# A change to a kernel

A Trainium2 kernel in raw Bass. Each change is traced through the code before it is run; then its result is given, and at the end why.

## The inputs

From the reference program:

~~~python
kernel_name = 'mk_perceiver_d2_seqx_r8_b15bf7'
~~~

The reference program's inputs, by name, type and shape:

~~~text
x: float32 [1, 64, 128]
ctx_1024: float32 [1, 6272, 128]
L0_xattn_Wq: float32 [128, 128]
L0_xattn_bq: float32 [128]
L0_xattn_Wk: float32 [128, 128]
L0_xattn_bk: float32 [128]
L0_xattn_Wv: float32 [128, 128]
L0_xattn_bv: float32 [128]
L0_xattn_Wo: float32 [128, 128]
L0_xattn_bo: float32 [128]
L0_attn_Wq: float32 [16, 64, 128]
L0_attn_bq: float32 [16, 64]
L0_attn_Wk: float32 [16, 64, 128]
L0_attn_bk: float32 [16, 64]
L0_attn_Wv: float32 [16, 64, 128]
L0_attn_bv: float32 [16, 64]
L0_attn_proj: float32 [1024, 128]
L0_ffn_router_w: float32 [128, 8]
L0_ffn_w1: float32 [8, 128, 128]
L0_ffn_w2: float32 [8, 128, 128]
L0_ffn_shared_gate_up: float32 [128, 256]
L0_ffn_shared_down: float32 [128, 128]
L0_ffn_shared_gate_w: float32 [128, 1]
L1_xattn_Wq: float32 [128, 128]
L1_xattn_bq: float32 [128]
L1_xattn_Wk: float32 [128, 128]
L1_xattn_bk: float32 [128]
L1_xattn_Wv: float32 [128, 128]
L1_xattn_bv: float32 [128]
L1_xattn_Wp: float32 [128, 128]
L1_xattn_bp: float32 [128]
L1_xattn_q_gamma: float32 [8]
L1_xattn_q_beta: float32 [8]
L1_xattn_k_gamma: float32 [8]
L1_xattn_k_beta: float32 [8]
L1_attn_qkv_w: float32 [384, 128]
L1_attn_qkv_b: float32 [384]
L1_attn_proj_w: float32 [128, 128]
L1_attn_proj_b: float32 [128]
L1_ffn_gate_w: float32 [128, 32]
L1_ffn_shared_gate_w: float32 [128, 256]
L1_ffn_shared_up_w: float32 [128, 256]
L1_ffn_shared_down_w: float32 [256, 128]
L1_ffn_routed_gate_w: float32 [32, 128, 256]
L1_ffn_routed_up_w: float32 [32, 128, 256]
L1_ffn_routed_down_w: float32 [32, 256, 128]
~~~

## The kernel

This version passes the check below. Parts that the changes do not touch are left out, as marked.

~~~python
from contextlib import ExitStack
import numpy as np
import concourse.bass as bass
from concourse import mybir
F32 = mybir.dt.float32
F32R = mybir.dt.float32r
U32 = mybir.dt.uint32
ALU = mybir.AluOpType
ACT = mybir.ActivationFunctionType
AX = mybir.AxisListType.X
P = 128
T = 64
D = 128
S = 6272
H = 16
DH = D // H
NG = 4
HG = H // NG
GC = HG * DH
GQ = HG * T
NT = S // P
BT = 4
NB = -(-NT // BT)
CW = BT * P
AUG = DH + 1
SH = 16
SD = 64
NP_ = SH // 2
E0, E1 = 8, 32
F0, F1 = 128, 256
EW = 3 * F1
EPS = 1e-5
XSCALE = DH ** -0.5
QROWS = 3 * GC
COPIES = P // GC
KC = [(0, 2), (2, 4), (4, 7), (7, 10), (10, NB)]
CTX_PIECES = [0, 512, 1536, 3072, 4608, S]
KEYS_AHEAD = 6
KEY_COPIES = (0, 1, 0)
SHIFT_ROWS = (3, 7)
STEPS_OF_GROUP = [[0]] + [[b, b + 1] for b in range(1, NB, 2)]
PROBS = 3
SCORE_BANKS = 3
ACC = 3
def halves(i):
    return [(t, min(t + 2, tiles(i))) for t in range(0, tiles(i), 2)]
def half_no(G, i, h=0):
    return G * HALVES + 2 * i + h
def slot_list():
    out = [("max", 1, 0), ("shift", 0, 0)]
    for g in range(1, NG):
        out += [("max", g, k) for k in range(1, NB)]
        if g + 1 < NG:
            out += [("max", g + 1, 0)]
        out += [("shift", g, 0)]
    return out
SLOTS = slot_list()
EARLY_SLOTS = 2
def slots_of_steps():
    out, at, blocks = [], EARLY_SLOTS, 0
    for g in range(NG):
        for step in STEPS_OF_GROUP:
            blocks += len(step)
            ahead = EARLY_SLOTS + 1 + -(-(NB + 1) * blocks // NB)
            upto = min(len(SLOTS) - (blocks < (NG - 1) * NB), ahead)
            out.append(list(range(at, upto)))
            at = upto
    assert at == len(SLOTS)
    return out
STEP_SLOTS = slots_of_steps()
READS_OF_LAYER = NB + len(SLOTS)
def uses_before(l):
    return l * READS_OF_LAYER + NB
STEPS = 2 * (NB + 1)
DONE = {"out": 4, "ln1": 6, "qk": 10, "v": 14, "probs": 16, "z": 16, "ln2": 18, "ffn": 24, "h": STEPS, "ln3": STEPS}
ACT_DONE = {"ln1": 4, "v": 10, "exp": 10, "ln2": 16, "ffn": 18, "ln3": STEPS}
HI_DONE = {"scores": 3, "z": 5, "h": 9, "y": 11}
def v_schedule(c):
    return range(c // 2 + 2, c // 2 + 3) if c in (-4, -2) else range(max(2, c + 2), min(NB, c + 3))
def v_bank(l, c):
    return 2 + c % 2 if l == 0 else c % 4
def width(c):
    return min(CW, S - c * CW)
def tiles(i):
    return min(BT, NT - i * BT)
HALVES = sum(len(halves(i)) for i in range(NB))
HE_CHUNKS = [(0, 2), (2, 8), (8, 16), (16, 24), (24, E1)]
FIRST = [("wk0", P, D), ("bk0", P, 1)]
EARLY = [("wv0", P, D), ("wq0x3", P, NG * QROWS), ("bq0x3", QROWS, NG), ("wo0", P, D)]
LATE = [("wqa", P, SH * SD), ("wka", P, SH * SD), ("wva", P, SH * SD), ("proja", P, NP_ * D),
        ("bqa", P, NP_), ("bka", P, NP_), ("bva", P, SH),
        ("w1", P, (E0 + 2) * F0), ("w2", P, E0 * D), ("sdown0", P, D), ("router0", P, E0 + 1)]
CONST = [("ident", P, P), ("avg", P, P), ("sel", P, 2 * AUG), ("fold", P, T), ("hmask", QROWS, HG),
         ("headmask", P, H), ("causal", P, T), ("iota", P, E1), ("cos", T, DH), ("sin", T, DH),
         ("qgb", QROWS, 2), ("kgb", P, 2), ("x", T, D)]
ROWS = [("bv0", T, D), ("bo0", T, D), ("bv1", T, D), ("bp1", T, D), ("bproj1", T, D), ("bqkv1", T, 3 * D)]
# ... lines 97 to 99 left out
PACKS = {"first": FIRST, "early": EARLY, "late": LATE, "const": CONST, "rows": ROWS, "small1": SMALL1, "raw1": RAW1, "tail1": TAIL1}
def words(pack):
    return sum(w for _, _, w in PACKS[pack])
NEAR = (3 * S - words("tail1")) // EW
assert (E1 - NEAR) * EW <= words("first") + words("early") + words("late")
def perceiver(nc, ctxT, packs, experts, out):
    with ExitStack() as ctx:
        def sb(name, shape, dt=F32):
            return ctx.enter_context(nc.sbuf_tensor(name, shape, dt))
        def sem(name):
            return ctx.enter_context(nc.semaphore(name))
        ps = ctx.enter_context(nc.psum_tensor("ps", [P, 8, 512], F32))
        arena = sb("arena", [P, 3 * S])
        ctx_sb, khi, klo = arena[:, 0:S], arena[:, S:2 * S], arena[:, 2 * S:3 * S]
        kst = sb("kst", [P, 2, S], F32R)
        qst = sb("qst", [P, NG, GQ], F32R)
        vaug = sb("vaug", [P, NT, H, AUG])
        prob = sb("prob", [P, PROBS, BT * GQ])
# ... lines 118 to 124 left out
        spread = sb("spread", [P, P])
# ... lines 126 to 134 left out
        mx = sb("mx", [P, 2, NB])
        mneg = sb("mneg", [P, 2])
        mhl = sb("mhl", [P, 2, GC])
# ... lines 138 to 143 left out
        view = {}
# ... lines 145 to 153 left out
        ident = view["ident"]
        yT = yT2[:, 0:T]
# ... lines 156 to 158 left out
        q_a, q_b, q_d, q_n = (scratch[:, k * GQ:(k + 1) * GQ] for k in range(4))
# ... lines 160 to 163 left out
        SL = (E0 + 2) // 2
# ... lines 165 to 170 left out
        def expert(e):
            return arena[:, e * EW:(e + 1) * EW] if e < NEAR else w0[:, (e - NEAR) * EW:(e - NEAR + 1) * EW]
# ... lines 173 to 188 left out
        max_made = sem("max_made")
        max_read = sem("max_read")
        shift_cols = sem("shift_cols")
        shift_ready = sem("shift_ready")
        scores_done = sem("scores_done")
        exp_done = sem("exp_done")
# ... lines 195 to 206 left out
        def nth(tag):
            return int(tag[2:]) + 1
        def ev(name):
            if name not in once:
                once[name] = sem(name)
            return once[name]
        block = ctx.enter_context(nc.Block())
        @block.sync
        def _(sp):
            def load(pack):
                t, at = base[pack]
                rmax = max(r for _, r, _ in PACKS[pack])
                sp.dma_start(t[0:rmax, at:at + words(pack)], packs[pack][0:rmax, :]).then_inc(in_pack[pack], 16)
            def stack(l, g, k):
                G = NG * l + g
                b0, b1 = KC[k]
                a, b = b0 * CW, min(b1 * CW, S)
                sp.wait_ge(k_split, l * NB + min(b1, NB))
                if G >= 2:
                    sp.wait_ge(scores_done, half_no(G - 2, 0) + min(2 * b1, HALVES))
                else:
                    sp.wait_ge(ones_set, G + 1)
                for c, low in enumerate(KEY_COPIES):
                    sp.dma_start(kst[c:P:COPIES, G % 2, a:b].bitcast(F32),
                                 (klo if low else khi)[g * GC:(g + 1) * GC, a:b]).then_inc(in_stack[G % 2][k], 16)
            def load_experts(i, e0, e1):
                t, at = (arena, e0 * EW) if e0 < NEAR else (w0, (e0 - NEAR) * EW)
                sp.dma_start(t[:, at:at + (e1 - e0) * EW], experts[:, e0 * EW:e1 * EW]).then_inc(in_exp[i], 16)
            def ctx_piece(i):
                a, b = CTX_PIECES[i], CTX_PIECES[i + 1]
                sp.dma_start(ctx_sb[:, a:b], ctxT[:, a:b]).then_inc(in_ctx[i], 16)
            load("first")
            for i in range(len(in_ctx)):
# ... lines 240 to 276 left out
        def _(pool):
            cols = kst[:, 0, :].bitcast(F32)
            nc.gpsimd.memset(cols[:, 0:2 * S // 3], 1.0)
            pool.wait_ge(ln_y, 1)
            nc.gpsimd.memset(cols[:, 2 * S // 3:S], 1.0).then_inc(ones_set, 1)
            pool.wait_ge(ones_set, 1)
            nc.gpsimd.memset(vaug[:, :, :, DH], 1.0).then_inc(v_ones, 1)
            pool.wait_ge(v_ones, 1)
            pool.wait_ge(q_ready, 1)
            nc.gpsimd.memset(kst[:, 1, :].bitcast(F32), 1.0).then_inc(ones_set, 1)
            pool.wait_ge(ones_set, 2)
            pool.wait_ge(av_done, NG * NB)
            nc.gpsimd.memset(flat[:, 0:1024], 0.0).then_inc(ev("qbd_zero"), 1)
            pool.wait_ge(ev("qbd_zero"), 1)
            nc.gpsimd.memset(qst[0:GC, :, :].bitcast(F32), 0.0).then_inc(ev("shift_zero"), 1)
            pool.wait_ge(ev("shift_zero"), 1)
            for c in range(NB):
                a, b = c * CW, c * CW + width(c)
                pool.wait_ge(k_rstd, c + 1)
                nc.gpsimd.tensor_tensor(klo[:, a:b], klo[:, a:b], khi[:, a:b], ALU.mult).then_inc(k_scaled, 1)
        @block.scalar
        def _(act):
            n = [0]
            def link(ins):
                n[0] += 1
                ins.then_inc(act_step, 1)
                act.wait_ge(act_step, n[0])
            act.dma_start(consts[:, :], packs["const"]).then_inc(in_pack["const"], 16)
            nc.scalar.preload_act_table_set("natural_log_exp_and_others")
            def v_out(l, c):
                k = tiles(c)
                act.wait_ge(v_proj, l * NB + c + 1)
                nc.scalar.activation(vaug[:, BT * c:BT * c + k, :, 0:DH],
                                     ps[:, v_bank(l, c), 0:k * D].rearrange("p (t h d) -> p t h d", t=k, h=H),
                                     ACT.Copy).then_inc(v_set, 1)
            def keys0(c):
                a, b = c * CW, c * CW + width(c)
                act.wait_ge(k_proj, c + 1)
                nc.scalar.activation(khi[:, a:b].bitcast(F32R), ps[:, c % 2, 0:width(c)], ACT.Identity,
                                     bias=view["bk0"]).then_inc(k_full, 1)
            key_step = [0]
            def keys_until(n):
                for step in range(key_step[0], n):
# ... lines 320 to 327 left out
                    if step % 2 and c >= 1:
                        v = (c - 1) % 2
                        a, b = (c - 1) * CW, (c - 1) * CW + width(c - 1)
                        act.wait_ge(k_var, c)
                        link(nc.scalar.activation(khi[:, a:b], ps[:, 2 + v, 0:b - a], ACT.Ln, bias=eps_col[:, 0:1]))
                        nc.scalar.activation(khi[:, a:b], khi[:, a:b], ACT.Exp, scale=-0.5).then_inc(k_rstd, 1)
                    key_step[0] = step + 1
            def exps(l):
                for g in range(NG):
                    for i in range(NB):
                        G = NG * l + g
                        B = G * NB + i
                        if B >= PROBS:
                            act.wait_ge(av_done, B - PROBS + 1)
                        for h, (t0, t1) in enumerate(halves(i)):
                            n = half_no(G, i, h)
                            act.wait_ge(scores_done, n + 1)
                            nc.scalar.activation(prob[:, B % PROBS, t0 * GQ:t1 * GQ],
                                                 ps[:, n % SCORE_BANKS, 0:(t1 - t0) * GQ],
                                                 ACT.Exp, scale=XSCALE).then_inc(exp_done, 1)
            def norm_std(tag):
                act.wait_ge(ln_var, nth(tag))
                link(nc.scalar.activation(lnv[:, 0:1], mv[:, 1:2], ACT.Ln, bias=eps_col[0:T, 0:1]))
                nc.scalar.activation(rstd[:, 0:1], lnv[:, 0:1], ACT.Exp, scale=-0.5).then_inc(ln_std, 1)
            act.wait_ge(ev("eps_set"), 1)
            norm_std("ln0")
            act.wait_ge(in_pack["first"], 16)
            for c in range(-KEYS_AHEAD, NB):
                if c + KEYS_AHEAD < NB:
# ... lines 357 to 413 left out
        def _(dve):
            n = [0]
            def link(ins):
                n[0] += 1
                ins.then_inc(dve_step, 1)
                dve.wait_ge(dve_step, n[0])
            V = nc.vector
            def norm(tag, copies=1):
                link(V.bn_stats(st6[:, :], x))
                V.bn_aggr(mv[:, :], st6[:, :]).then_inc(ln_var, 1)
                dve.wait_ge(ln_var, nth(tag))
                dve.wait_ge(ln_std, nth(tag))
                V.tensor_scalar(y[:, :], x, mv[:, 0:1], rstd[:, 0:1], ALU.subtract, ALU.mult).then_inc(ln_y, 1)
                dve.wait_ge(ln_ps, nth(tag))
                V.tensor_copy(yT2[:, 0:copies * T].rearrange("p (c t) -> p c t", t=T),
                              ps[:, 7, 0:T].unsqueeze(1).to_broadcast([P, copies, T])).then_inc(ln_yT, 1)
            def stack_queries(rows):
                V.tensor_copy(q_b.bitcast(F32R), rows)
                link(V.tensor_scalar(q_a, rows, qsel[:, 2:3], None, ALU.mult))
                for h in range(HG):
                    r = slice(h * GC, (h + 1) * GC)
                    last = V.scalar_tensor_tensor(qst[r, :, h * T:(h + 1) * T], q_b[r, :].rearrange("p (g q) -> p g q", g=NG),
                                                  qsel[r, COPIES:COPIES + 1], q_a[r, :].rearrange("p (g q) -> p g q", g=NG),
                                                  ALU.mult, ALU.add)
                last.then_inc(q_ready, 1)
            def max_pair(n, k):
                dve.wait_ge(max_made, n + 1)
                b0 = 4 + 2 * (n % 2)
                V.tensor_reduce(mx[:, :, k], ps[:, b0:b0 + 2, 0:width(k)], AX, ALU.max).then_inc(max_read, 1)
                if k == NB - 1:
                    shift(n + 1)
            def max_slot(l, s):
                kind, g, k = SLOTS[s]
                n = uses_before(l) + s
                if kind == "max":
                    max_pair(n, k)
                    return
                dve.wait_ge(max_made, n + 1)
                V.tensor_tensor(qst[0:GC, g, :], ps[0:GC, 4 + 2 * (n % 2), 0:GQ], qst[0:GC, g, :].bitcast(F32),
                                ALU.add).then_inc(shift_ready, 1)
                dve.wait_ge(shift_ready, NG * l + g + 1)
                dve.sem_inc(max_read, 1)
            def shift(reads):
                dve.wait_ge(max_read, reads)
                link(V.tensor_reduce(mneg[:, :], mx[:, :, :], AX, ALU.max))
                link(V.tensor_scalar(mneg[:, :], mneg[:, :], -1.0, None, ALU.mult))
                hi, lo = (mhl[:, :, r] for r in SHIFT_ROWS)
                link(V.tensor_copy(hi.bitcast(F32R), mneg[:, :]))
                V.tensor_tensor(lo.bitcast(F32R), mneg[:, :], hi, ALU.subtract).then_inc(shift_cols, 1)
            def copy_acc(G):
                dve.wait_ge(av_done, NB * (G + 1))
                if G >= 1:
                    dve.wait_ge(o_ready, G)
                V.tensor_copy(avsb[:, :], ps[:, ACC, 0:GQ]).then_inc(acc_copied, 1)
            key_step = [0]
            def keys_until(n):
                for c in range(key_step[0], min(n, NB)):
                    a, b = c * CW, c * CW + width(c)
                    dve.wait_ge(k_scaled, c + 1)
                    V.tensor_scalar(khi[:, a:b].bitcast(F32R), klo[:, a:b], view["kgb"][:, 1:2], None,
                                    ALU.add).then_inc(k_full, 1)
                    dve.wait_ge(k_full, NB + c + 1)
                    V.scalar_tensor_tensor(klo[:, a:b], klo[:, a:b], view["kgb"][:, 1:2], khi[:, a:b],
                                           ALU.add, ALU.subtract).then_inc(k_split, 1)
                    key_step[0] = c + 1
            def split(c):
                a, b = c * CW, c * CW + width(c)
                dve.wait_ge(k_full, c + 1)
                V.scalar_tensor_tensor(klo[:, a:b], ps[:, c % 2, 0:width(c)], view["bk0"], khi[:, a:b],
                                       ALU.add, ALU.subtract).then_inc(k_split, 1)
            def cross(l):
                G0 = NG * l
                for k in range(NB):
                    if l == 0 and k + KEYS_AHEAD < NB:
                        split(k + KEYS_AHEAD)
                    max_pair(l * READS_OF_LAYER + k, k)
                for s in range(EARLY_SLOTS):
                    max_slot(l, s)
                for n, slots in enumerate(STEP_SLOTS):
                    g, j = divmod(n, len(STEPS_OF_GROUP))
                    for s in slots:
                        max_slot(l, s)
                    if j == 0 and g >= 1:
                        copy_acc(G0 + g - 1)
                    if l == 0 and g == NG - 1 and j == 1:
                        dve.wait_ge(ev("l1_wkps"), 1)
                        V.tensor_copy(wk1c[:, :], ps[:, 7, 0:D])
                        V.tensor_copy(bk1c[:, :], ps[:, 7, D:D + 1])
                        V.tensor_tensor(bk1g[:, :], ps[:, 7, D:D + 1], view["kgb"][:, 0:1], ALU.mult)
                        V.tensor_copy(bq1c[:, :], ps[:, 7, D + 1:D + 2])
                        V.tensor_copy(qgb1[0:QROWS, :], view["qgb"])
                        V.tensor_copy(qgb1[QROWS:P, :], ps[QROWS:P, 7, D + 2:D + 4]).then_inc(ev("l1_wk"), 1)
                        dve.wait_ge(ev("l1_wqps"), 1)
                        V.tensor_copy(wq1c[:, :], ps[:, 5, 0:D]).then_inc(ev("l1_weights"), 1)
                copy_acc(G0 + NG - 1)
            def cross_out(l, bv, bo, tag):
                dve.wait_ge(o_ready, NG * (l + 1))
                o = ps[0:T, ACC, GQ:GQ + H * AUG].rearrange("p (h a) -> p h a", a=AUG)
                link(V.reciprocal(stat[0:T, 0:H], o[:, :, DH]))
                att = y[:, :].rearrange("p (h a) -> p h a", a=DH)
                link(V.tensor_tensor(att, o[:, :, 0:DH], stat[0:T, 0:H].unsqueeze(2).to_broadcast([T, H, DH]), ALU.mult))
                V.tensor_tensor(y[:, :], y[:, :], bv, ALU.add).then_inc(ev(f"{tag}_att"), 1)
                link(V.tensor_tensor(x, x, bo, ALU.add))
                dve.wait_ge(ev(f"{tag}_attps"), 1)
                V.tensor_copy(attT[:, :], ps[:, 6, 0:T]).then_inc(ev(f"{tag}_attT"), 1)
                dve.wait_ge(ev(f"{tag}_proj"), 1)
                link(V.tensor_tensor(x, ps[0:T, 6, 128:256], x, ALU.add))
            def shifted_scores(tag):
                s3 = sa_s[:].rearrange("p (j k) -> p j k", k=T)
                scores3 = ps[:, 6, :].rearrange("p (j k) -> p j k", k=T)
                dve.wait_ge(ev(f"{tag}_scores"), 1)
                link(V.tensor_reduce(stat[:, 0:8], scores3, AX, ALU.max))
                V.tensor_tensor(s3, scores3, stat[:, 0:8].unsqueeze(2).to_broadcast([P, 8, T]),
                                ALU.subtract).then_inc(ev(f"{tag}_shifted"), 1)
            def turned(tag, half):
                dve.wait_ge(ev(f"{tag}_pT"), half + 1)
                V.tensor_copy(sa_pT[0:T, half * 512:(half + 1) * 512], ps[0:T, 4 + half, :]).then_inc(ev(f"{tag}_pTs"), 1)
# ... lines 531 to 537 left out
            V.tensor_copy(spread.rearrange("p (j c) -> p j c", c=COPIES),
                          q_n[:, 0:GC].unsqueeze(2).to_broadcast([P, GC, COPIES])).then_inc(ev("spread"), 1)
            link(V.tensor_tensor(qsel[:, COPIES:], qsel[:, 0:1], qsel[:, 1:2], ALU.add))
            link(V.tensor_tensor(qsel[:, COPIES:], qsel[:, COPIES:], qsel[:, 2:3], ALU.subtract))
            norm("ln0")
            dve.wait_ge(in_pack["first"], 16)
            split(0)
            dve.wait_ge(in_pack["early"], 16)
            dve.wait_ge(ev("q0_ps"), 1)
            link(V.tensor_copy(q_n[:, T:T + 1], ps[:, 6, T:T + 1]))
            for g in range(NG):
                r = slice(g * GC, (g + 1) * GC)
                last = V.tensor_scalar(q_d[r, g * T:(g + 1) * T], ps[r, 6, 0:T], q_n[r, T:T + 1], None, ALU.add)
            last.then_inc(ev("q0_n"), 1)
            dve.wait_ge(ev("q0_rows"), 1)
            stack_queries(ps[:, 6, GQ:2 * GQ])
            for c in range(1, KEYS_AHEAD):
                split(c)
            cross(0)
# ... lines 557 to 629 left out
                r = slice(g * GC, (g + 1) * GC)
                last = V.tensor_scalar(q_d[r, g * T:(g + 1) * T], q_n[r, 0:T], qgb1[r, 0:1], qgb1[r, 1:2], ALU.mult, ALU.add)
            last.then_inc(ev("q1_n"), 1)
            dve.wait_ge(ev("shift_zero"), 1)
            dve.wait_ge(ev("q1_rows"), 1)
            stack_queries(ps[:, 6, GQ:2 * GQ])
            cross(1)
# ... lines 637 to 699 left out
            EC = 8
# ... lines 701 to 725 left out
        def _(pe):
            mm = nc.tensor.matmul
            def one(out_, lhsT, rhs, start=True, stop=True):
                return mm(out_, lhsT, rhs, start=start, stop=stop, skip_group_check=True)
            key_step = [0]
            def keys_until(n):
                for step in range(key_step[0], n):
                    c = step // 2
                    if step % 2 == 0 and c < NB:
                        key_chunk(1, c, wk1c[:, :])
                    if step % 2 and c >= 1:
                        var_chunk(c - 1)
                    key_step[0] = step + 1
            def yT_of(tag):
                pe.wait_ge(ln_y, nth(tag))
                nc.tensor.transpose(ps[:, 7, 0:T], y[:, :], ident[0:T, 0:T]).then_inc(ln_ps, 1)
                pe.wait_ge(ln_yT, nth(tag))
            def key_chunk(l, c, w):
                a, b = c * CW, c * CW + width(c)
                if l == 0:
                    for i in range(len(in_ctx)):
                        if CTX_PIECES[i] <= a < CTX_PIECES[i + 1]:
                            pe.wait_ge(in_ctx[i], 16)
                if c >= 2:
                    pe.wait_ge(k_split if l == 0 else k_sq, c - 1)
                one(ps[:, c % 2, 0:width(c)], w, ctx_sb[:, a:b]).then_inc(k_proj, 1)
            def var_chunk(c):
                a, b = c * CW, c * CW + width(c)
                pe.wait_ge(k_sq, c + 1)
                if c >= 2:
                    pe.wait_ge(k_rstd, c - 1)
                one(ps[:, 2 + c % 2, 0:width(c)], view["avg"], khi[:, a:b]).then_inc(k_var, 1)
            def v_chunk(l, c, w):
                ring = 2 if l == 0 else 4
                if c >= ring:
                    pe.wait_ge(v_set, l * NB + c + 1 - ring)
                for t in range(tiles(c)):
                    a = (BT * c + t) * P
                    last = one(ps[:, v_bank(l, c), t * D:(t + 1) * D], ctx_sb[:, a:a + P], w)
                last.then_inc(v_proj, 1)
            def stack_there(G, k):
                for j, (b0, b1) in enumerate(KC):
                    if b0 == k:
                        pe.wait_ge(in_stack[G % 2][j], 48 * (G // 2 + 1))
            def max_pair(n, G, k):
                stack_there(G, k)
                if n >= 2:
                    pe.wait_ge(max_read, n - 1)
                a, b = k * CW, k * CW + width(k)
                for p in range(2):
                    r = slice(p * P // 2, (p + 1) * P // 2)
                    last = one(ps[:, 4 + 2 * (n % 2) + p, 0:width(k)], qst[r, G % NG, p * P:(p + 1) * P], kst[r, G % 2, a:b])
                last.then_inc(max_made, 1)
            def max_slot(l, s):
                kind, g, k = SLOTS[s]
                n = uses_before(l) + s
                if kind == "max":
                    max_pair(n, NG * l + g, k)
                    return
                pe.wait_ge(shift_cols, NG * l + g + 1)
                pe.wait_ge(max_read, n - 1)
                for p in range(2):
                    last = one(ps[0:GC, 4 + 2 * (n % 2), p * P:(p + 1) * P], mhl[:, p, :], ident)
                last.then_inc(max_made, 1)
            def scores(G, i):
                if i == 0:
                    pe.wait_ge(shift_ready, G + 1)
                for h, (t0, t1) in enumerate(halves(i)):
                    n = half_no(G, i, h)
                    if n % (NG * HALVES) >= SCORE_BANKS:
                        pe.wait_ge(exp_done, n - SCORE_BANKS + 1)
                    for t in range(t0, t1):
                        a = (BT * i + t) * P
                        last = one(ps[:, n % SCORE_BANKS, (t - t0) * GQ:(t - t0 + 1) * GQ], kst[:, G % 2, a:a + P],
                                   qst[:, G % NG, :])
                    last.then_inc(scores_done, 1)
            def weighted(G, i):
                B = NB * G + i
                g = G % NG
                pe.wait_ge(exp_done, half_no(G, i) + len(halves(i)))
                if i == 0 and G >= 1:
                    pe.wait_ge(acc_copied, G)
                for p in range(2):
                    for t in range(tiles(i)):
                        h = HG * g + 2 * p
                        last = one(ps[32 * t:32 * t + 2 * AUG, ACC, p * P:(p + 1) * P],
                                   vaug[:, BT * i + t, h:h + 2, :].rearrange("p h a -> p (h a)"),
                                   prob[:, B % PROBS, t * GQ + p * P:t * GQ + (p + 1) * P],
                                   start=(i == 0 and p == 0), stop=(i == NB - 1))
                last.then_inc(av_done, 1)
            def gather(G):
                g = G % NG
                pe.wait_ge(acc_copied, G + 1)
                for h in range(HG):
                    c = GQ + (HG * g + h) * AUG
                    last = one(ps[0:T, ACC, c:c + AUG], avsb[:, h * T:(h + 1) * T],
                               view["sel"][:, (h % 2) * AUG:(h % 2 + 1) * AUG], start=False)
                last.then_inc(o_ready, 1)
            def cross(l):
                G0 = NG * l
                for s in range(EARLY_SLOTS):
                    max_slot(l, s)
                before = []
                for n, slots in enumerate(STEP_SLOTS):
                    g, j = divmod(n, len(STEPS_OF_GROUP))
                    here = [(G0 + g, i) for i in STEPS_OF_GROUP[j]]
                    left = list(slots)
                    for G, i in here:
                        scores(G, i)
                        if left:
                            max_slot(l, left.pop(0))
                    for s in left:
                        max_slot(l, s)
                    for G, i in before:
                        weighted(G, i)
                    if j == 1 and g >= 1:
                        gather(G0 + g - 1)
                    if l == 0 and g == NG - 1 and j == 1:
                        pe.wait_ge(in_pack["raw1"], 16)
                        pe.wait_ge(max_read, READS_OF_LAYER)
                        one(ps[:, 7, 0:D], view["wk1"], view["cen"])
                        one(ps[:, 7, D:D + 1], view["cen"], view["bk1"])
                        for q in range(NG):
                            one(ps[q * GC:(q + 1) * GC, 7, D + 1:D + 2], view["cen"][0:QROWS, 0:GC], view["bq1x3"][:, q:q + 1])
                        one(ps[QROWS:P, 7, D + 2:D + 4], ident[0:QROWS, 0:GC], view["qgb"]).then_inc(ev("l1_wkps"), 1)
                        one(ps[:, 5, 0:D], view["wq1"], view["cen"]).then_inc(ev("l1_wqps"), 1)
                    before = here
                for G, i in before:
                    weighted(G, i)
                gather(G0 + NG - 1)
            def cross_out(w, tag):
                pe.wait_ge(ev(f"{tag}_att"), 1)
                nc.tensor.transpose(ps[:, 6, 0:T], y[:, :], ident[0:T, 0:T]).then_inc(ev(f"{tag}_attps"), 1)
                pe.wait_ge(ev(f"{tag}_attT"), 1)
                one(ps[0:T, 6, 128:256], attT[:, :], w).then_inc(ev(f"{tag}_proj"), 1)
            def causal_mask():
                one(ps[:, 6, :], ident, view["causal"].unsqueeze(1).to_broadcast([P, 8, T]), stop=False)
            def turn_probs(tag, ready, steps=0):
                pe.wait_ge(ev(ready), 1)
                for j in range(8):
                    last = nc.tensor.transpose(ps[0:T, 4 + j // 4, (j % 4) * P:(j % 4 + 1) * P], sa_s[:, j * T:(j + 1) * T], ident)
                    if j % 4 == 3:
                        last.then_inc(ev(f"{tag}_pT"), 1)
                keys_until(steps)
                pe.wait_ge(ev(f"{tag}_pTs"), 2)
# ... lines 871 to 874 left out
            pe.wait_ge(in_pack["early"], 16)
            for g in range(NG):
                r = slice(g * GC, (g + 1) * GC)
                one(ps[r, 6, 0:T], view["wq0x3"][:, g * QROWS:g * QROWS + GC], yT[:, :])
            for g in range(NG):
                r = slice(g * GC, (g + 1) * GC)
                last = one(ps[r, 6, T:T + 1], ident[0:QROWS, 0:GC], view["bq0x3"][:, g:g + 1])
            last.then_inc(ev("q0_ps"), 1)
            for c in range(-KEYS_AHEAD, NB):
                if 0 < c + KEYS_AHEAD < NB:
                    key_chunk(0, c + KEYS_AHEAD, view["wk0"])
                if c == 1 - KEYS_AHEAD:
                    pe.wait_ge(ev("q0_n"), 1)
                    pe.wait_ge(ev("spread"), 1)
                    one(ps[:, 6, GQ:2 * GQ], spread[:, :], q_d).then_inc(ev("q0_rows"), 1)
                if c == 0:
                    pe.wait_ge(q_ready, 1)
                if c >= 0:
                    max_pair(c, 0, c)
                for v in v_schedule(c):
                    v_chunk(0, v, view["wv0"])
            pe.wait_ge(v_set, NB)
# ... lines 897 to 960 left out
            yT_of("ln3")
            one(ps[:, 6, 0:T], wq1c[:, :], yT[:, :]).then_inc(ev("q1_ps"), 1)
            pe.wait_ge(k_rstd, NB)
            v_chunk(1, 2, view["wv1"])
            pe.wait_ge(ev("q1_sq"), 1)
            one(ps[:, 6, T:2 * T], view["avg"], q_n[:, 0:T]).then_inc(ev("q1_var"), 1)
            v_chunk(1, 3, view["wv1"])
            pe.wait_ge(ev("q1_n"), 1)
            one(ps[:, 6, GQ:2 * GQ], spread[:, :], q_d).then_inc(ev("q1_rows"), 1)
            pe.wait_ge(q_ready, 2)
            for c in range(NB):
                max_pair(READS_OF_LAYER + c, NG, c)
                for v in range(4 + (NB - 4) * c // NB, 4 + (NB - 4) * (c + 1) // NB):
                    v_chunk(1, v, view["wv1"])
            pe.wait_ge(v_set, 2 * NB)
            cross(1)
            cross_out(view["wp1"], "x1")
            yT_of("ln4")
            pe.wait_ge(in_pack["tail1"], 16)
            one(ps[0:T, 4, 0:2 * D], yT[:, :], view["wqkv1"][:, 0:2 * D]).then_inc(ev("sa1_qkps"), 1)
            one(ps[0:T, 5, 0:D], yT[:, :], view["wqkv1"][:, 2 * D:3 * D]).then_inc(ev("sa1_vps"), 1)
            causal_mask()
            pe.wait_ge(ev("sa1_rope"), 1)
# ... lines 984 to 1039 left out
def _constants():
    c = {}
    head = np.arange(P) // DH
    same = (head[:, None] == head[None, :]).astype(np.float32) / DH
# ... lines 1044 to 1047 left out
    c["cen3"] = np.concatenate([np.tile(cen[:, g * GC:(g + 1) * GC], (1, 3)) for g in range(NG)], axis=1)
# ... lines 1049 to 1055 left out
    c["iota"] = np.tile(np.arange(E1, dtype=np.float32), (P, 1))
# ... lines 1057 to 1063 left out
def _blocks(w, n):
    return w.reshape(n, P, -1).transpose(1, 0, 2).reshape(P, -1)
def _layout(i):
    a = dict(_constants())
    rep = lambda v: np.broadcast_to(v[None, :], (T, v.shape[0]))
    g3 = lambda w: np.concatenate([np.tile(w[:, g * GC:(g + 1) * GC], (1, 3)) for g in range(NG)], axis=1)
    b3 = lambda b: np.tile(b.reshape(NG, GC).T, (3, 1))
# ... lines 1071 to 1077 left out
    a["bva"] = np.tile(i["L0_attn_bv"].T, (2, 1))
# ... lines 1079 to 1090 left out
    gb = np.stack([np.tile(i["L1_xattn_q_gamma"], H), np.tile(i["L1_xattn_q_beta"], H)], axis=1)
    a["qgb"] = gb[:QROWS]
    a["kgb"] = np.stack([np.tile(i["L1_xattn_k_gamma"], H), np.tile(i["L1_xattn_k_beta"], H)], axis=1)
# ... lines 1094 to 1100 left out
        at = 0
# ... lines 1102 to 1110 left out
def kernel(**inputs):
    import concourse.bacc as _bacc
    from concourse.bass_utils import run_bass_kernel_spmd as _run
    i = {k: np.asarray(v) for k, v in inputs.items()}
    ctxT, packs, experts = _layout(i)
    arrays = {"in_ctxT": ctxT, "in_experts": experts, **{"in_" + n: a for n, a in packs.items()}}
    nc = _bacc.Bacc("TRN2", target_bir_lowering=False, num_devices=1)
    aps = {n: nc.dram_tensor(n, a.shape, mybir.dt.from_np(a.dtype), kind="ExternalInput").ap() for n, a in arrays.items()}
    out = nc.dram_tensor("out", (T, D), F32, kind="ExternalOutput").ap()
    perceiver(nc, aps["in_ctxT"], {n: aps["in_" + n] for n in packs}, aps["in_experts"], out)
    r = _run(nc, [arrays], core_ids=[0])
    return r.results[0]["out"].reshape(1, T, D)
~~~

## The check

Each version is built for the chip and then run in the instruction-level simulator with its race detector on. The run must end, and the outputs must be finite and agree with the reference within bounds. A version can fail by a data race, a semaphore race, a deadlock, NaN or inf, wrong values, a read of memory that it has not written, or a refusal by the build. The simulator fills memory that was never written with NaN and refuses most reads of bytes that still belong to an earlier tile.

## Change 1, to the kernel above

~~~diff
--- before.py
+++ after.py
@@ -38,52 +38,42 @@
 KEYS_AHEAD = 6
 KEY_COPIES = (0, 1, 0)
 SHIFT_ROWS = (3, 7)
+HALF = P // 2
 STEPS_OF_GROUP = [[0]] + [[b, b + 1] for b in range(1, NB, 2)]
 PROBS = 3
-SCORE_BANKS = 3
-ACC = 3
-def halves(i):
-    return [(t, min(t + 2, tiles(i))) for t in range(0, tiles(i), 2)]
-def half_no(G, i, h=0):
-    return G * HALVES + 2 * i + h
-def slot_list():
-    out = [("max", 1, 0), ("shift", 0, 0)]
-    for g in range(1, NG):
-        out += [("max", g, k) for k in range(1, NB)]
-        if g + 1 < NG:
-            out += [("max", g + 1, 0)]
-        out += [("shift", g, 0)]
-    return out
-SLOTS = slot_list()
-EARLY_SLOTS = 2
-def slots_of_steps():
-    out, at, blocks = [], EARLY_SLOTS, 0
-    for g in range(NG):
-        for step in STEPS_OF_GROUP:
-            blocks += len(step)
-            ahead = EARLY_SLOTS + 1 + -(-(NB + 1) * blocks // NB)
-            upto = min(len(SLOTS) - (blocks < (NG - 1) * NB), ahead)
-            out.append(list(range(at, upto)))
-            at = upto
-    assert at == len(SLOTS)
-    return out
-STEP_SLOTS = slots_of_steps()
-READS_OF_LAYER = NB + len(SLOTS)
-def uses_before(l):
-    return l * READS_OF_LAYER + NB
+MAX_BANKS = (4, 5, 7)
+ACC = 6
+def slots_of_group(g):
+    if g + 1 == NG:
+        return [None] * 2 * len(STEPS_OF_GROUP)
+    out = [("max", g + 1, k) for k in range(2, NB)]
+    out += [("max", g + 2, 0), ("max", g + 2, 1)] if g + 2 < NG else [None, None]
+    return out + [("shift", g + 1, 0)]
+EARLY_SLOTS = [("max", 1, 0), ("max", 1, 1), ("shift", 0, 0)]
+SLOTS = EARLY_SLOTS + [slot for g in range(NG) for slot in slots_of_group(g)]
+def uses(slots):
+    return sum(2 if slot[0] == "max" else 1 for slot in slots if slot)
+USES_OF_LAYER = 2 * NB + uses(SLOTS)
+def slot_no(l, s):
+    made = NB + sum(1 for slot in SLOTS[:s] if slot)
+    of_layer = NB + sum(1 for slot in SLOTS if slot)
+    return l * of_layer + made, l * USES_OF_LAYER + 2 * NB + uses(SLOTS[:s])
+def chunk_no(l, k):
+    return slot_no(l, 0)[0] - NB + k, l * USES_OF_LAYER + 2 * k
 STEPS = 2 * (NB + 1)
 DONE = {"out": 4, "ln1": 6, "qk": 10, "v": 14, "probs": 16, "z": 16, "ln2": 18, "ffn": 24, "h": STEPS, "ln3": STEPS}
 ACT_DONE = {"ln1": 4, "v": 10, "exp": 10, "ln2": 16, "ffn": 18, "ln3": STEPS}
 HI_DONE = {"scores": 3, "z": 5, "h": 9, "y": 11}
 def v_schedule(c):
-    return range(c // 2 + 2, c // 2 + 3) if c in (-4, -2) else range(max(2, c + 2), min(NB, c + 3))
+    done = [0, 0, 1, 1, 2, 2] + [2 + min(6, -(-2 * n // 3)) + max(0, 3 * (n - 8) // 4) for n in range(NB)] + [NB]
+    at = c + KEYS_AHEAD
+    return range(done[at - 1] if at else 0, done[at] if c + 1 < NB else NB)
 def v_bank(l, c):
     return 2 + c % 2 if l == 0 else c % 4
 def width(c):
     return min(CW, S - c * CW)
 def tiles(i):
     return min(BT, NT - i * BT)
-HALVES = sum(len(halves(i)) for i in range(NB))
 HE_CHUNKS = [(0, 2), (2, 8), (8, 16), (16, 24), (24, E1)]
 FIRST = [("wk0", P, D), ("bk0", P, 1)]
 EARLY = [("wv0", P, D), ("wq0x3", P, NG * QROWS), ("bq0x3", QROWS, NG), ("wo0", P, D)]
@@ -223,7 +213,7 @@
                 a, b = b0 * CW, min(b1 * CW, S)
                 sp.wait_ge(k_split, l * NB + min(b1, NB))
                 if G >= 2:
-                    sp.wait_ge(scores_done, half_no(G - 2, 0) + min(2 * b1, HALVES))
+                    sp.wait_ge(scores_done, NB * (G - 2) + b1)
                 else:
                     sp.wait_ge(ones_set, G + 1)
                 for c, low in enumerate(KEY_COPIES):
@@ -288,8 +278,10 @@
             pool.wait_ge(av_done, NG * NB)
             nc.gpsimd.memset(flat[:, 0:1024], 0.0).then_inc(ev("qbd_zero"), 1)
             pool.wait_ge(ev("qbd_zero"), 1)
-            nc.gpsimd.memset(qst[0:GC, :, :].bitcast(F32), 0.0).then_inc(ev("shift_zero"), 1)
-            pool.wait_ge(ev("shift_zero"), 1)
+            for p in range(2):
+                nc.gpsimd.memset(qst[p * HALF:p * HALF + GC, :, p * P + T:(p + 1) * P].bitcast(F32),
+                                 0.0).then_inc(ev("shift_zero"), 1)
+                pool.wait_ge(ev("shift_zero"), p + 1)
             for c in range(NB):
                 a, b = c * CW, c * CW + width(c)
                 pool.wait_ge(k_rstd, c + 1)
@@ -339,12 +331,10 @@
                         B = G * NB + i
                         if B >= PROBS:
                             act.wait_ge(av_done, B - PROBS + 1)
-                        for h, (t0, t1) in enumerate(halves(i)):
-                            n = half_no(G, i, h)
-                            act.wait_ge(scores_done, n + 1)
-                            nc.scalar.activation(prob[:, B % PROBS, t0 * GQ:t1 * GQ],
-                                                 ps[:, n % SCORE_BANKS, 0:(t1 - t0) * GQ],
-                                                 ACT.Exp, scale=XSCALE).then_inc(exp_done, 1)
+                        act.wait_ge(scores_done, B + 1)
+                        b0, w = 2 * (B % 2), tiles(i) * P
+                        nc.scalar.activation(prob[:, B % PROBS, :].rearrange("p (u c) -> p u c", u=2)[:, :, 0:w],
+                                             ps[:, b0:b0 + 2, 0:w], ACT.Exp, scale=XSCALE).then_inc(exp_done, 1)
             def norm_std(tag):
                 act.wait_ge(ln_var, nth(tag))
                 link(nc.scalar.activation(lnv[:, 0:1], mv[:, 1:2], ACT.Ln, bias=eps_col[0:T, 0:1]))
@@ -436,22 +426,26 @@
                                                   qsel[r, COPIES:COPIES + 1], q_a[r, :].rearrange("p (g q) -> p g q", g=NG),
                                                   ALU.mult, ALU.add)
                 last.then_inc(q_ready, 1)
-            def max_pair(n, k):
+            def max_pair(n, u, k):
                 dve.wait_ge(max_made, n + 1)
-                b0 = 4 + 2 * (n % 2)
-                V.tensor_reduce(mx[:, :, k], ps[:, b0:b0 + 2, 0:width(k)], AX, ALU.max).then_inc(max_read, 1)
+                for p in range(2):
+                    V.reduce_max(mx[:, p, k:k + 1], ps[:, MAX_BANKS[(u + p) % 3], 0:width(k)], AX).then_inc(max_read, 1)
                 if k == NB - 1:
-                    shift(n + 1)
+                    shift(u + 2)
             def max_slot(l, s):
+                if SLOTS[s] is None:
+                    return
                 kind, g, k = SLOTS[s]
-                n = uses_before(l) + s
+                n, u = slot_no(l, s)
                 if kind == "max":
-                    max_pair(n, k)
+                    max_pair(n, u, k)
                     return
                 dve.wait_ge(max_made, n + 1)
-                V.tensor_tensor(qst[0:GC, g, :], ps[0:GC, 4 + 2 * (n % 2), 0:GQ], qst[0:GC, g, :].bitcast(F32),
-                                ALU.add).then_inc(shift_ready, 1)
-                dve.wait_ge(shift_ready, NG * l + g + 1)
+                for p in range(2):
+                    r, c = slice(p * HALF, p * HALF + GC), slice(p * P, (p + 1) * P)
+                    V.tensor_tensor(qst[r, g, c], ps[r, MAX_BANKS[u % 3], 0:P], qst[r, g, c].bitcast(F32),
+                                    ALU.add).then_inc(shift_ready, 1)
+                dve.wait_ge(shift_ready, 2 * (NG * l + g + 1))
                 dve.sem_inc(max_read, 1)
             def shift(reads):
                 dve.wait_ge(max_read, reads)
@@ -486,13 +480,13 @@
                 for k in range(NB):
                     if l == 0 and k + KEYS_AHEAD < NB:
                         split(k + KEYS_AHEAD)
-                    max_pair(l * READS_OF_LAYER + k, k)
-                for s in range(EARLY_SLOTS):
+                    max_pair(*chunk_no(l, k), k)
+                for s in range(len(EARLY_SLOTS)):
                     max_slot(l, s)
-                for n, slots in enumerate(STEP_SLOTS):
+                for n in range(NG * len(STEPS_OF_GROUP)):
                     g, j = divmod(n, len(STEPS_OF_GROUP))
-                    for s in slots:
-                        max_slot(l, s)
+                    for s in range(2):
+                        max_slot(l, len(EARLY_SLOTS) + 2 * n + s)
                     if j == 0 and g >= 1:
                         copy_acc(G0 + g - 1)
                     if l == 0 and g == NG - 1 and j == 1:
@@ -630,7 +624,7 @@
                 r = slice(g * GC, (g + 1) * GC)
                 last = V.tensor_scalar(q_d[r, g * T:(g + 1) * T], q_n[r, 0:T], qgb1[r, 0:1], qgb1[r, 1:2], ALU.mult, ALU.add)
             last.then_inc(ev("q1_n"), 1)
-            dve.wait_ge(ev("shift_zero"), 1)
+            dve.wait_ge(ev("shift_zero"), 2)
             dve.wait_ge(ev("q1_rows"), 1)
             stack_queries(ps[:, 6, GQ:2 * GQ])
             cross(1)
@@ -767,42 +761,45 @@
                 for j, (b0, b1) in enumerate(KC):
                     if b0 == k:
                         pe.wait_ge(in_stack[G % 2][j], 48 * (G // 2 + 1))
-            def max_pair(n, G, k):
+            def max_pair(n, u, G, k):
                 stack_there(G, k)
-                if n >= 2:
-                    pe.wait_ge(max_read, n - 1)
+                if u >= 3:
+                    pe.wait_ge(max_read, u - 1)
                 a, b = k * CW, k * CW + width(k)
                 for p in range(2):
-                    r = slice(p * P // 2, (p + 1) * P // 2)
-                    last = one(ps[:, 4 + 2 * (n % 2) + p, 0:width(k)], qst[r, G % NG, p * P:(p + 1) * P], kst[r, G % 2, a:b])
+                    r = slice(p * HALF, (p + 1) * HALF)
+                    last = one(ps[:, MAX_BANKS[(u + p) % 3], 0:width(k)], qst[r, G % NG, p * P:(p + 1) * P], kst[r, G % 2, a:b])
                 last.then_inc(max_made, 1)
             def max_slot(l, s):
+                if SLOTS[s] is None:
+                    return
                 kind, g, k = SLOTS[s]
-                n = uses_before(l) + s
+                n, u = slot_no(l, s)
                 if kind == "max":
-                    max_pair(n, NG * l + g, k)
+                    max_pair(n, u, NG * l + g, k)
                     return
                 pe.wait_ge(shift_cols, NG * l + g + 1)
-                pe.wait_ge(max_read, n - 1)
+                pe.wait_ge(max_read, u - 2)
                 for p in range(2):
-                    last = one(ps[0:GC, 4 + 2 * (n % 2), p * P:(p + 1) * P], mhl[:, p, :], ident)
+                    last = one(ps[p * HALF:p * HALF + GC, MAX_BANKS[u % 3], 0:P], mhl[:, p, :], ident)
                 last.then_inc(max_made, 1)
             def scores(G, i):
+                B = NB * G + i
                 if i == 0:
-                    pe.wait_ge(shift_ready, G + 1)
-                for h, (t0, t1) in enumerate(halves(i)):
-                    n = half_no(G, i, h)
-                    if n % (NG * HALVES) >= SCORE_BANKS:
-                        pe.wait_ge(exp_done, n - SCORE_BANKS + 1)
-                    for t in range(t0, t1):
-                        a = (BT * i + t) * P
-                        last = one(ps[:, n % SCORE_BANKS, (t - t0) * GQ:(t - t0 + 1) * GQ], kst[:, G % 2, a:a + P],
-                                   qst[:, G % NG, :])
-                    last.then_inc(scores_done, 1)
+                    pe.wait_ge(shift_ready, 2 * (G + 1))
+                if B % (NG * NB) >= 2:
+                    pe.wait_ge(exp_done, B - 1)
+                for t in range(tiles(i)):
+                    a = (BT * i + t) * P
+                    for p in range(2):
+                        r = slice(p * HALF, (p + 1) * HALF)
+                        last = one(ps[:, 2 * (B % 2) + p, t * P:(t + 1) * P], kst[r, G % 2, a:a + P],
+                                   qst[r, G % NG, p * P:(p + 1) * P])
+                last.then_inc(scores_done, 1)
             def weighted(G, i):
                 B = NB * G + i
                 g = G % NG
-                pe.wait_ge(exp_done, half_no(G, i) + len(halves(i)))
+                pe.wait_ge(exp_done, B + 1)
                 if i == 0 and G >= 1:
                     pe.wait_ge(acc_copied, G)
                 for p in range(2):
@@ -810,7 +807,7 @@
                         h = HG * g + 2 * p
                         last = one(ps[32 * t:32 * t + 2 * AUG, ACC, p * P:(p + 1) * P],
                                    vaug[:, BT * i + t, h:h + 2, :].rearrange("p h a -> p (h a)"),
-                                   prob[:, B % PROBS, t * GQ + p * P:t * GQ + (p + 1) * P],
+                                   prob[:, B % PROBS, p * BT * P + t * P:p * BT * P + (t + 1) * P],
                                    start=(i == 0 and p == 0), stop=(i == NB - 1))
                 last.then_inc(av_done, 1)
             def gather(G):
@@ -823,26 +820,23 @@
                 last.then_inc(o_ready, 1)
             def cross(l):
                 G0 = NG * l
-                for s in range(EARLY_SLOTS):
+                for s in range(len(EARLY_SLOTS)):
                     max_slot(l, s)
                 before = []
-                for n, slots in enumerate(STEP_SLOTS):
+                for n in range(NG * len(STEPS_OF_GROUP)):
                     g, j = divmod(n, len(STEPS_OF_GROUP))
                     here = [(G0 + g, i) for i in STEPS_OF_GROUP[j]]
-                    left = list(slots)
+                    max_slot(l, len(EARLY_SLOTS) + 2 * n)
                     for G, i in here:
                         scores(G, i)
-                        if left:
-                            max_slot(l, left.pop(0))
-                    for s in left:
-                        max_slot(l, s)
+                    max_slot(l, len(EARLY_SLOTS) + 2 * n + 1)
                     for G, i in before:
                         weighted(G, i)
                     if j == 1 and g >= 1:
                         gather(G0 + g - 1)
                     if l == 0 and g == NG - 1 and j == 1:
                         pe.wait_ge(in_pack["raw1"], 16)
-                        pe.wait_ge(max_read, READS_OF_LAYER)
+                        pe.wait_ge(max_read, USES_OF_LAYER)
                         one(ps[:, 7, 0:D], view["wk1"], view["cen"])
                         one(ps[:, 7, D:D + 1], view["cen"], view["bk1"])
                         for q in range(NG):
@@ -890,7 +884,7 @@
                 if c == 0:
                     pe.wait_ge(q_ready, 1)
                 if c >= 0:
-                    max_pair(c, 0, c)
+                    max_pair(*chunk_no(0, c), 0, c)
                 for v in v_schedule(c):
                     v_chunk(0, v, view["wv0"])
             pe.wait_ge(v_set, NB)
@@ -969,8 +963,8 @@
             one(ps[:, 6, GQ:2 * GQ], spread[:, :], q_d).then_inc(ev("q1_rows"), 1)
             pe.wait_ge(q_ready, 2)
             for c in range(NB):
-                max_pair(READS_OF_LAYER + c, NG, c)
-                for v in range(4 + (NB - 4) * c // NB, 4 + (NB - 4) * (c + 1) // NB):
+                max_pair(*chunk_no(1, c), NG, c)
+                for v in range(4 + (NB - 6) * c // NB, 4 + (NB - 6) * (c + 1) // NB if c + 1 < NB else NB):
                     v_chunk(1, v, view["wv1"])
             pe.wait_ge(v_set, 2 * NB)
             cross(1)
~~~

### Trace

1. The diff, hunk by hunk.
- Constants: three score banks, halves and ACC bank 3 become MAX_BANKS (4, 5, 7), ACC = 6, one flat SLOTS list with `slot_no`/`chunk_no` (n counts pairs, u counts bank uses), and a new `v_schedule`.
- SP `stack`: the `scores_done` threshold counts blocks.
- Pool: two memsets on `qst`; `shift_zero` reaches 2.
- ACT `exps`: one activation over two banks per block, into a re-laid `prob`.
- DVE `max_pair`: two `reduce_max`, two `max_read` increments. `max_slot`: two adds on partitions 0:32 and 64:96, two `shift_ready` increments.
- DVE `cross` loops and the `shift_zero` wait.
- PE `max_pair`, shift slot, `scores`, `weighted`, `cross`, the `max_read` wait before the l1 weights, both chunk loops.

2. Numbers. NT = 49, NB = 13, `tiles(12)` = 1, `width(12)` = 128, GC = 32, COPIES = 4, GQ = 256. STEPS_OF_GROUP has 7 steps. `slots_of_group(0)`: 11 maxes (k 2..12), 2 more, 1 shift: 14 = 2*7. For g = 2 two None replace the next group's maxes; for g = 3 all 14 are None. Maxes in SLOTS: 2 + 13 + 13 + 11 = 39, shifts 4, uses 82. USES_OF_LAYER = 26 + 82 = 108, which equals 4*13*2 + 4. The l1 wait `pe.wait_ge(max_read, USES_OF_LAYER)` therefore matches the increments.

3. Do half contractions still compute the scores? Head h's rows are h*32..h*32+31 and its columns h*64 onward, so rows `p*64:(p+1)*64` with columns `p*128:(p+1)*128` hold heads 2p and 2p+1. The shift must then sit in each half: `qst[p*HALF:p*HALF+GC, g, c]`, rows 3, 7 and 67, 71. All are 3 mod 4, the copy of `kst` left at 1.0 because KEY_COPIES fills only c = 0, 1, 2. Arithmetic agrees.

4. Is the shift erased for layer 1? `stack_queries` rewrites rows 0:32 columns 0:64 and rows 64:96 columns 128:192. The Pool memsets cover columns 64:128 and 192:256 of those rows, after `av_done` 52, and DVE waits for 2. All dirty columns are covered. The first zeroing of `qst` is in lines left out.

5. Score banks. Block B uses banks 2*(B%2) and +1. `pe.wait_ge(exp_done, B - 1)` means blocks 0..B-2 were read, right for two buffers. At the layer start B%52 is 0 or 1, and banks 0 to 3 were released by `v_set` and by DVE, whose `shift_ready` PE awaits. The two row tiles write different banks, as the Trainium skill's PSUM page requires of row tiles that write at the same time. `prob` is written as u*512 + column and read as `p*BT*P + t*P`: the same layout.

6. ACC bank 6. Queries occupy bank 6 before; `q_ready` follows their read. `gather` ends at 256 + 16*9 = 400, inside the bank. `weighted` starts once per quadrant t at i = 0, p = 0; p = 1 finds clear bits and overwrites. `cross_out` overwrites bank 6 only after `x*_att`, which follows the reads of o. Closed.

7. Max banks, the ring of three. Pair u writes banks u%3 and (u+1)%3 of the list. The second was last used by use u-2, so `max_read` must be at least u-1. The code:
`if u >= 3: pe.wait_ge(max_read, u - 1)`.
Layer 0, k = 0: u = 0, banks 4 and 5. k = 1: u = 2, banks MAX_BANKS[2] = 7 and MAX_BANKS[3%3] = 4. Bank 4 holds use 0, so `max_read >= 1` is needed, yet 2 >= 3 is false and no wait is issued. k = 2: u = 4, banks 5 and 7, wait 3: right. Only u = 2 escapes.

8. Could another wait order PE's second write to bank 4 after DVE's `reduce_max` of use 0? PE between the two pairs: `v_schedule(0)` gives range(done[5], done[6]) = range(2, 2), empty. Then c = 1 runs `key_chunk(0, 7)`, waiting for an `in_ctx` DMA and `k_split >= 6`. Splits 0..5 supply that 6; DVE issues `split(1)`..`split(5)` before `cross(0)`, and there even `split(6)` precedes `max_pair(0)`. No `k_split` wait reaches past the reduction.

9. What of `stack_there(0, 1)`? KC starts at 0, 2, 4, 7, 10, so k = 1 waits for nothing. `max_made` runs from PE to DVE only. Thus the matmul with p = 1 of pair k = 1 writes bank 4, all partitions, columns 0:512, while DVE's `V.reduce_max(mx[:, 0, 0:1], ps[:, 4, 0:512])` may still be reading the same bytes. `key_chunk(0, 7)` and the first half matmul lie between, which is delay, not order. The engines are independent, and the PSUM page says an overlapping access by two engines to one bank and quadrant raises a collision.

10. Remaining waits. Shift slot: bank u%3 last held use u-3, and `max_read >= u - 2` covers it. Its two matmuls target quadrants 0 and 2 of one bank, each starting its own zero region. `shift(u + 2)` waits for both reductions of k = 12 before `mx` is reused by the next group. `stack` for G >= 2 waits for block b1 of group G-2; max(g+2, 0) comes after `scores` of blocks 9 and 10, and needs b1 = 2, so no cycle appears there. Layer 1 starts at u = 108 with wait 107, well satisfied.

11. Legality: partition starts 0 and 64, PSUM outputs at most 512 columns, and the two-bank activation reads at most 1024 elements. The Trainium skill allows a ScalarE read of PSUM of that size. Nothing refused is visible.

12. Weighing. Counts, layouts and later waits hold. The one fault is the guard `u >= 3` where u = 2 already reuses bank 4. It is met at the second key chunk of layer 0, on every schedule, as an access pair with no ordering path. Forecast: the race detector reports PE's write of bank 4 against DVE's read. Wrong maxima would be a later and milder consequence, since the maximum only stabilises the exponentials.

Verdict before the run: it fails with a data race (chance of passing: 6 in 100).

### Result

The version failed with a data race.

~~~text
PsumBankConflict: PSUM bank conflict (core 0): PE WRITE(ps) and the earlier PE WRITE(ps) both use PSUM bank 4, partitions 0-31, and nothing orders them: the earlier instruction is PE instruction #26 and engine PE is only synchronized with PE instructions through #24. PSUM collision: two Tensor Engine matmuls from different row tiles (stationary operands at SBUF partitions 0 and 64, tiling mode 64x128) write the same PSUM bank quadrant (partitions 0-127 and 0-127) without ordering. The PE array runs different row tiles of one tiling mode concurrently; on trn2 this is NRT error 1004 (PSUM_COLLISION) at 4 or more fp32 columns per matmul and silently wrong sums at 1-2 columns.
Prior Instruction I-1757 :  PE Matmult wait:S[in_stack00]>=48 out=[dt.float32@ps_set+2048:[[4096, 128], [1, 512]]] in=[dt.float32r@kst_set:[[12544, 64], [1, 512]], dt.float32r@qst_set:[[1024, 64], [1, 128]]] start_tensor_calc=True stop_tensor_calc=True tile_size=(64, 128) tile_position=(0, 0) 
Current Instruction I-1763 :  PE Matmult out=[dt.float32@ps_set+2048:[[4096, 128], [1, 512]]] in=[dt.float32r@kst_set+803328:[[12544, 64], [1, 512]], dt.float32r@qst_set+65664:[[1024, 64], [1, 128]]] start_tensor_calc=True stop_tensor_calc=True tile_size=(64, 128) tile_position=(64, 0)  update:S[max_made]++1
~~~

## Trying a fix

Step 7 found this guard: pair `u = 2` skips its wait. The message names PE's two writes of bank 4, use 0 from partition 0 and pair `u = 2`'s `p = 1` from partition 64, not PE against DVE. One `max_read` wait orders both hazards.

~~~diff
--- before.py
+++ after.py
@@ -764,5 +764,5 @@
             def max_pair(n, u, G, k):
                 stack_there(G, k)
-                if u >= 3:
+                if u >= 2:
                     pe.wait_ge(max_read, u - 1)
                 a, b = k * CW, k * CW + width(k)
~~~

At `u = 2` PE now waits for `max_read` 1, which follows DVE's wait on `max_made` and its read of use 0, so both row tiles and the reader are ordered. DVE can supply that increment without the next pair, so no cycle forms. Later ring waits, shift slots and score banks recount correctly. The remaining risk is in left-out lines that touch banks 6 or 7, or in a fault the early stop hid. Chance of passing: 85 in 100.

The patched version read memory that it had not written, or went out of bounds.

~~~text
RuntimeError: Attempt to read data for psum tensor ps (id: 1) accessed memory that's partially uninitialized
~~~

### A second try, on top of the first

The run shows the first fault gone and another that it hid. The message names `ps` but no bank or reader, so the place is recounted. `copy_acc` reads `ps[:, ACC, 0:GQ]` on all 128 partitions, while `weighted` writes only `2 * AUG` = 18 of each 32. Bank 3 had been filled by the value chunks. The change sets `ACC = 6` and takes bank 6 out of the maxima; before the first `weighted`, the printed writes there cover columns 0 to 64 and 256 to 511. Columns 65 to 255 of the gap partitions are unwritten. A repair must give them finite values, since `gather` contracts over all of `avsb`. A narrower copy would leave its gaps to left-out lines, and banks 0 to 3 hold scores. A linked clear at the start of DVE's `cross` serves both layers.

~~~diff
--- before.py
+++ after.py
@@ -478,4 +478,5 @@
             def cross(l):
                 G0 = NG * l
+                link(V.memset(ps[:, ACC, 0:GQ], 0.0))
                 for k in range(NB):
                     if l == 0 and k + KEYS_AHEAD < NB:
~~~

The clear follows the query reads of bank 6 and the wait on `q0_rows` or `q1_rows`. PE's next printed write there is `weighted`, behind `shift_ready` from DVE, so the order holds both ways. Its first matmul per quadrant clears the bits, so the zeros change no sum. `link` keeps its own count. With columns 256 to 511 filled by the query rows, bank 6 is whole. The risk left is a third fault, or a bank 6 user in left-out lines. Chance of passing: 86 in 100.

The patched version passed the check.

The run confirms that the guard and the clear together pass; it was not run on a chip. The run between them tested the guard alone and lost the race report, so both hunks are cures. The `u = 2` wait gives up PE's overlap with DVE's first read, an order the bank needs. By the printed lines the clear is needed only in layer 0: bank 6 stays written, so layer 1's memset and link are extra. No further place to mend shows.

## Why change 1 failed

The deciding rule, in the first message and on the Trainium skill's PSUM page, is that different row tiles of one tiling mode must not write one bank and quadrant unsynchronised. The earlier kernel tied bank to row tile with `4 + 2 * (n % 2) + p`, so the two halves of a pair, which are different row tiles, never shared a bank, and its guard `n >= 2` covered the first reuse. The ring of three breaks that tie.

The second fault has its own rule: in the simulator a VectorE read may cover only written bytes, and a matmul writes only the partitions its output names. Before the change `v_chunk` had filled bank 3 on all 128 partitions, so the 14 rows of each 32 that `weighted` leaves alone held finite values for `copy_acc`.

On a chip the PSUM page gives PSUM_COLLISION for overlapping matmuls of this width; whether these two would overlap in time was not run. DVE's read of bank 4 was equally unordered. The unwritten rows would hold whatever an earlier kernel left, which may be finite or not.

The trace in hindsight. The verdict, a data race, was right. Step 7 decided it: "2 >= 3 is false and no wait is issued", with bank 4 reused at `u = 2`.

Step 12 is false where it says "the race detector reports PE's write of bank 4 against DVE's read". The reported pair is two PE writes. Step 5 cited the row-tile rule for the score banks, but steps 7 to 9 did not apply it to the ring.

Step 12 is also false in "The one fault is the guard". With the guard mended, the next run stopped at a read of unwritten PSUM, and clearing columns 0:256 of bank 6 made the patched version pass. Step 6 ended its account of that bank with "Closed." after checking order, size and bits. It did not compare the rows that `weighted` writes with the rows that `copy_acc` reads.

To carry over. When a PSUM ring changes length so that row tiles rotate through its banks, test the first reuse against the wait's guard, and check PE writes against earlier PE writes from another row tile as well as against the reader. When an accumulator moves to another bank, check that every row and column its reader covers has been written there.
